# A change to a kernel

A Trainium2 kernel in raw Bass. Each change is traced through the code before it is run; then its result is given, and at the end why.

## The inputs

From the reference program:

~~~python
kernel_name = 'mk_xattn_ffn_d2_seqx_r4_d4caa7'
~~~

The reference program's inputs, by name, type and shape:

~~~text
x: float32 [32, 112, 256]
ctx_1024: float32 [32, 375, 256]
L0_xattn_Wk: float32 [256, 256]
L0_xattn_Wv: float32 [256, 256]
L0_xattn_bv: float32 [256]
L0_xattn_Wq: float32 [256, 256]
L0_xattn_bq: float32 [256]
L0_xattn_Wo: float32 [256, 256]
L0_xattn_bo: float32 [256]
L0_ffn_gate_kernel: float32 [256, 16]
L0_ffn_gate_bias: float32 [16]
L0_ffn_w_gate: float32 [16, 256, 128]
L0_ffn_w_up: float32 [16, 256, 128]
L0_ffn_w_down: float32 [16, 128, 256]
L0_ffn_sw_gate: float32 [256, 256]
L0_ffn_sw_up: float32 [256, 256]
L0_ffn_sw_down: float32 [256, 256]
L1_xattn_Wq: float32 [256, 256]
L1_xattn_bq: float32 [256]
L1_xattn_Wk: float32 [256, 256]
L1_xattn_bk: float32 [256]
L1_xattn_Wv: float32 [256, 256]
L1_xattn_bv: float32 [256]
L1_xattn_Wo: float32 [256, 256]
L1_xattn_bo: float32 [256]
L1_ffn_ew: float32 [6, 3]
L1_ffn_act_w: float32 [6]
L1_ffn_We: float32 [20, 256, 256]
L1_ffn_be: float32 [20, 256]
L1_ffn_Wq: float32 [6, 256, 256]
L1_ffn_Wk: float32 [6, 256, 256]
L1_ffn_Wv: float32 [6, 256, 256]
L1_ffn_Wo: float32 [6, 256, 256]
L1_ffn_ln_g: float32 [256]
L1_ffn_ln_b: float32 [256]
~~~

## The kernel

This version passes the check below. Parts that the changes do not touch are left out, as marked.

~~~python
from contextlib import ExitStack
import concourse.bass as bass
import numpy as np
from concourse import mybir
ALU = mybir.AluOpType
ACT = mybir.ActivationFunctionType
AX = mybir.AxisListType.X
F32 = mybir.dt.float32
I32 = mybir.dt.int32
P = 128
B, S, D = 32, 112, 256
SC = 375
NT, CT = 3, 125
NB = 4
T = NB * S
G = B // NB
DC = D // P
E, M = 16, 128
NG, GE = 4, 4
XH, XD = 16, 16
NODES, PREV = 6, 5
FH, FD = 8, 32
STRIPS = 4
L0_EPS, DAG_EPS = 1e-5, 1e-6
MASKED = -1e30
DAG = []
_at = 0
for _c in range(NODES):
# ... lines 29 to 36 stand in the diff
    with ExitStack() as ctx:
        def sb(name, shape, dt=F32):
            return ctx.enter_context(nc.sbuf_tensor(name, shape, dt))
        def sem(name):
# ... lines 41 to 52 stand in the diff
        f_kk = sb("f_kk", [P, NODES, DC, D])
        f_vv = sb("f_vv", [P, NODES, DC, D])
        f_wo = sb("f_wo", [P, NODES, DC, D])
        ident = sb("ident", [P, P])
        causal = sb("causal", [S, S])
        earlier = sb("earlier", [S, E * E])
        later_n = sb("later_n", [S, E])
        gbias = sb("gbias", [S, E])
        bias0 = sb("bias0", [S, D])
        bo1 = sb("bo1", [S, D])
        ln_g = sb("ln_g", [S, D])
        ln_b = sb("ln_b", [S, D])
        half_mask = sb("half_mask", [P, 2])
# ... lines 66 to 78 stand in the diff
            n = int(np.prod(shape))
            v = arena[:, at[0]:at[0] + n]
            at[0] += n
            assert at[0] <= ARENA, at[0]
            names = "abcd"[:len(shape)]
# ... lines 84 to 93 stand in the diff
        shared_at = at[0]
        pr0 = cut(NB, SC)
        qT, oT = cut(DC, T), cut(DC, T)
        pT0 = cut(2, NT * S)
        at[0] = shared_at
        sig, choice = cut(NB, E), cut(NB, E)
        pmax, padd = cut(NB * NG, 2), cut(NB * NG, 2)
        gscore = cut(NB * NG)
        gless, glink = cut(NB, NG * NG), cut(NB, NG * NG)
        grank, gback = cut(NB, NG), cut(NB, NG)
        rank, back = cut(NB, E), cut(NB, E)
        comb, csum = cut(NB, E), cut(NB)
        less = cut(NB, E * E)
        combT = cut(T)
        th, inter = cut(2, T), cut(2, T)
# ... lines 109 to 125 stand in the diff
        RING = 8
        nmax, nbias = sb("nmax", [S, RING, NB]), sb("nbias", [S, RING, NB])
        rsum, rinv = sb("rsum", [S, RING, NB]), sb("rinv", [S, RING, NB])
        setup_loaded = sem("setup_loaded")
        fused = sem("fused")
        fused_copied = sem("fused_copied")
        loaded = sem("loaded")
        inputs_used = sem("inputs_used")
# ... lines 134 to 137 left out
        q_ps, q_ready = sem("q_ps"), sem("q_ready")
        s_ps, max_ready = sem("s_ps"), sem("max_ready")
        masked = sem("masked")
        exp_done = sem("exp_done")
        t_ps, t_copied = sem("t_ps"), sem("t_copied")
        o_ps, o_ready = sem("o_ps"), sem("o_ready")
# ... lines 144 to 150 left out
        k_ps, k_ready = sem("k_ps"), sem("k_ready")
        v_ps, v_ready, v_zero = sem("v_ps"), sem("v_ready"), sem("v_zero")
        e_ps, e_ready = sem("e_ps"), sem("e_ready")
        rinv_ready, normed = sem("rinv_ready"), sem("normed")
        node_ready = sem("node_ready")
        fin_ps = sem("fin_ps")
        result = sem("result")
        stored = sem("stored")
        go_pe, go_act, go_dve, go_pool = sem("go_pe"), sem("go_act"), sem("go_dve"), sem("go_pool")
        per_iteration = [
            setup_loaded, fused, fused_copied, loaded, inputs_used, vec, norm_ready, turned, xnT_ready,
            q_ps, q_ready, s_ps, max_ready, masked, exp_done, t_ps, t_copied, o_ps, o_ready, out_ps,
            bias_added, logit_ps, sig_ready, comb_ready, combT_ps, combT_ready, gu_ps, th_ready, h1_done,
            h2_done, cb_ps, inter_ready, down_ps, k_ps, k_ready, v_ps, v_ready, v_zero, e_ps, e_ready,
            rinv_ready, normed, node_ready, fin_ps, result, stored,
# ... lines 166 to 177 stand in the diff
                for s in per_iteration:
                    sp.sem_clear(s)
                for s in (go_pe, go_act, go_dve, go_pool):
                    sp.sem_inc(s, 1)
            n = [0]
            def load(dst, src):
                n[0] += 16
                sp.dma_start(dst, src).then_inc(setup_loaded, 16)
            load(wq0[:], rows(a["L0_xattn_Wq"]))
            load(wk0[:], rows(a["L0_xattn_Wk"]))
            load(wv0[:], rows(a["L0_xattn_Wv"]))
            load(wo0[:], rows(a["L0_xattn_WoT"]))
            for i in range(NODES):
                load(weT[:, i], rows(a["L1_ffn_WeT"][DAG[i][1][1]]))
                load(weT[:, NODES + i], rows(a["L1_ffn_WeT"][DAG[i][2][1]]))
                load(f_edge[:, i], rows(a["L1_ffn_We"][DAG[i][0][1]]))
                load(wkv[:, i], rows(a["L1_ffn_Wk"][i]))
                load(wkv[:, NODES + i], rows(a["L1_ffn_Wv"][i]))
                load(f_wq[:, i], rows(a["L1_ffn_Wq"][i]))
                load(f_wo[:, i], rows(a["L1_ffn_Wo"][i]))
            load(x_wq[:], rows(a["L1_xattn_WqT"]))
            load(x_wk[:], rows(a["L1_xattn_WkT"]))
            load(x_wv[:], rows(a["L1_xattn_WvT"]))
            load(x_wo[:], rows(a["L1_xattn_WoT"]))
            load(gatek[:], rows(a["L0_ffn_gate_kernel"]))
# ... lines 203 to 229 left out
            sp.wait_ge(setup_loaded, n[0])
            counts["setup"] = n[0]
            def load_group(g):
                sp.dma_start(xg[0:S], a["x"][bass.ds(g * T, T), :].rearrange("(b s) d -> s b d", s=S)).then_inc(loaded, 16)
                for b in range(NB):
                    sp.dma_start(ctxg[0:CT, b], a["ctx"][bass.ds((g * NB + b) * SC, SC), :].rearrange(
                        "(t p) d -> p t d", p=CT)).then_inc(loaded, 16)
                sp.dma_start(ctxT[:], a["ctxT"][:, bass.ds(g * NB * SC, NB * SC)].rearrange(
                    "(c p) s -> p c s", p=P)).then_inc(loaded, 16)
            def store_group(g, dst, src):
                sp.wait_ge(result, 2)
                sp.dma_start(dst[bass.ds(g * T, T), :].rearrange("(b s) d -> s b d", s=S), src[0:S]).then_inc(stored, 16)
                sp.wait_ge(stored, 16)
            LOADS = 16 * (2 + NB)
            sp.wait_ge(result, 1)
            load_group(0)
            sp.wait_ge(loaded, LOADS)
            release()
            with sp.Fori(0, G - 1) as g:
                sp.wait_ge(inputs_used, 1)
                load_group(g + 1)
                store_group(g, x2_dram, xn)
                sp.wait_ge(loaded, LOADS)
                release()
            store_group(G - 1, x2_dram, xn)
            def load_group2(g):
                sp.dma_start(yg[0:S], x2_dram[bass.ds(g * T, T), :].rearrange("(b s) d -> s b d", s=S)).then_inc(loaded, 16)
                for c in range(DC):
# ... lines 258 to 270 stand in the diff
        def _(pe):
            mm = nc.tensor.matmul
            pe.wait_ge(setup_loaded, counts["setup"])
            jobs = [(wq0, wk0), (wv0, wo0)] + [(weT[:, i], wkv[:, i]) for i in range(2 * NODES)]
            for i, (lhsT, rhs) in enumerate(jobs):
                if i >= 8:
                    pe.wait_ge(fused_copied, i - 7)
                for o in range(DC):
                    for c in range(DC):
                        last = mm(bank[i % 8][:, o * D:(o + 1) * D], lhsT[:, c, o * P:(o + 1) * P], rhs[:, c, :],
# ... lines 281 to 284 left out
            for o in range(DC):
                for c in range(DC):
                    mm(bank[i % 8][:, o:o + 1], wk0[:, c, o * P:(o + 1) * P], raw_bq0[:, c:c + 1],
                       start=(c == 0), stop=(c == DC - 1))
            for k in range(2 * NODES):
# ... lines 290 to 300 left out
            def go():
                pe.wait_ge(go_pe, 1)
                pe.sem_clear(go_pe)
            def turn(k):
                for b in range(NB):
                    pe.wait_ge(norm_ready, NB * k + b + 1)
                    for c in range(DC):
                        src = (xn if phase == 1 else yn)[0:S, b, c * P:(c + 1) * P]
                        last = nc.tensor.transpose(bank[c][:, b * S:(b + 1) * S], src, ident[0:S, 0:S])
                last.then_inc(turned, 1)
            def project(bank0, w, xT, done):
                for o in range(DC):
                    for c in range(DC):
                        last = mm(bank[bank0 + o][:, 0:T], w[:, c, o * P:(o + 1) * P], xT[:, c, :],
                                  start=(c == 0), stop=(c == DC - 1))
                    last.then_inc(done, 1)
            def project_tokens(bank0, xT, w, done):
                for b in range(NB):
                    for c in range(DC):
                        last = mm(bank[bank0 + b // 2][0:S, (b % 2) * D:(b % 2 + 1) * D],
                                  xT[:, c, b * S:(b + 1) * S], w[:, c, :], start=(c == 0), stop=(c == DC - 1))
                    if b % 2:
                        last.then_inc(done, 1)
            phase = 1
            with pe.Fori(0, G):
# ... lines 326 to 329 left out
                pe.wait_ge(q_ready, DC)
                for b in range(NB):
# ... lines 332 to 334 left out
                    last.then_inc(s_ps, 1)
                for i in range(NB + 1):
                    if i < NB:
                        pe.wait_ge(exp_done, i + 1)
                        if i >= 2:
                            pe.wait_ge(t_copied, i - 1)
# ... lines 341 to 343 left out
                        last.then_inc(t_ps, 1)
                    if i >= 1:
                        b = i - 1
                        pe.wait_ge(t_copied, b + 1)
# ... lines 348 to 351 left out
                        last.then_inc(o_ps, 1)
# ... lines 353 to 361 left out
                for k in range(E + 3):
                    if k < E + 2:
# ... lines 364 to 367 left out
                        for w, bk in ((w_gate, 4), (w_up, 6)):
                            for c in range(DC):
                                last = mm(bank[bk + k % 2][:, 0:T], w[:, k, c, :], xnT[:, c, :],
                                          start=(c == 0), stop=(c == DC - 1))
                        last.then_inc(gu_ps, 1)
                    if k == 1:
                        pe.wait_ge(comb_ready, 1)
                        for b in range(NB):
                            last = nc.tensor.transpose(bank[3][0:E, b * S:(b + 1) * S], comb[0:S, b, :], ident[0:S, 0:S])
                        last.then_inc(combT_ps, 1)
                    if 2 <= k < E + 2:
# ... lines 379 to 381 left out
                        mm(bank[2 + k % 2][:, 0:T], ident[0:E, k - 2:k - 1].to_broadcast([E, P]), combT[0:E, :],
                           start=True, stop=True).then_inc(cb_ps, 1)
                    if k >= 1:
                        pe.wait_ge(inter_ready, k)
                        for b in range(NB):
                            last = mm(bank[b // 2][0:S, (b % 2) * D:(b % 2 + 1) * D],
# ... lines 388 to 455 stand in the diff
                for b in range(NB):
                    for c in range(DC):
                        last = nc.tensor.transpose(bank[2 + b // 2][0:S, (b % 2) * D + c * P:(b % 2) * D + (c + 1) * P],
                                                   node[NODES][:, c, b * S:(b + 1) * S], ident[:, :])
                    if b % 2:
                        last.then_inc(fin_ps, 1)
        @block.scalar
        def _(act):
            def go():
                act.wait_ge(go_act, 1)
                act.sem_clear(go_act)
            def take_turned(k, dst):
                act.wait_ge(turned, k + 1)
                for c in range(DC):
                    nc.scalar.activation(dst[:, c, :], bank[c][:, 0:T], ACT.Identity).then_inc(xnT_ready, 1)
            with act.Fori(0, G):
                go()
                take_turned(0, xnT)
                for o in range(DC):
                    act.wait_ge(q_ps, o + 1)
                    nc.scalar.activation(qT[:, o, :], bank[2 + o][:, 0:T], ACT.Identity,
                                         bias=bq0[:, o:o + 1]).then_inc(q_ready, 1)
                for b in range(NB):
                    act.wait_ge(max_ready, b + 1)
                    nc.scalar.activation(pr0[0:S, b, :], bank[4 + b][0:S, 0:SC], ACT.Exp, bias=nbias[:, 0, b:b + 1],
                                         scale=float(D) ** -0.5, accum_out=rsum[:, 0, b:b + 1]).then_inc(exp_done, 1)
                act.wait_ge(o_ps, NB)
                for c in range(DC):
                    nc.scalar.activation(oT[:, c, :], bank[2 + c][:, 0:T], ACT.Identity).then_inc(o_ready, 1)
                take_turned(1, xnT)
                act.wait_ge(logit_ps, 1)
                nc.scalar.activation(sig[0:S], bank[2][0:S, 0:NB * E].rearrange("p (b e) -> p b e", b=NB),
                                     ACT.Tanh, scale=0.5).then_inc(sig_ready, 1)
                for k in range(E + 2):
                    act.wait_ge(gu_ps, k + 1)
                    if k >= 2:
# ... lines 492 to 541 stand in the diff
            chain = [0]
            def link(ins):
                chain[0] += 1
                ins.then_inc(vec, 1)
                dve.wait_ge(vec, chain[0])
            def go():
                dve.wait_ge(go_dve, 1)
                dve.sem_clear(go_dve)
                chain[0] = 0
            def layernorm(dst, src, eps, k):
                if k:
                    dve.wait_ge(norm_ready, NB * k)
                for b in range(NB):
                    last = V.bn_stats(stats[:, b, :], src[0:S, b, :])
                link(last)
                for b in range(NB):
                    last = V.bn_aggr(mv[:, b, :], stats[:, b, :])
                link(last)
                link(V.tensor_scalar(rs_v[:], mv[:, :, 1], eps, None, ALU.add))
                link(V.tensor_single_scalar(rs_y[:].bitcast(I32), rs_v[:].bitcast(I32), 1, ALU.arith_shift_right))
                link(V.tensor_scalar(rs_y[:].bitcast(I32), rs_y[:].bitcast(I32), -1.0, float(0x5F3759DF), ALU.mult, ALU.add))
                for _ in range(4):
                    link(V.tensor_tensor(rs_t[:], rs_v[:], rs_y[:], ALU.mult))
                    link(V.scalar_tensor_tensor(rs_t[:], rs_t[:], -0.5, rs_y[:], ALU.mult, ALU.mult))
                    link(V.scalar_tensor_tensor(rs_y[:], rs_t[:], 1.5, rs_y[:], ALU.add, ALU.mult))
                for b in range(NB):
                    V.tensor_scalar(dst[0:S, b, :], src[0:S, b, :], mv[:, b, 0:1], rs_y[:, b:b + 1],
# ... lines 569 to 575 stand in the diff
                dve.wait_ge(fused, i + 1)
                V.tensor_copy(dst, bank[i % 8][:, :].rearrange("p (c n) -> p c n", c=DC)).then_inc(fused_copied, 1)
            i = len(dsts)
            dve.wait_ge(fused, i + 1)
            V.tensor_copy(bq0[:], bank[i % 8][:, 0:DC])
            for k in range(2):
                last = V.tensor_tensor(be_kv[:, k], bank[i % 8][:, 2 + k * NODES * DC:2 + (k + 1) * NODES * DC].rearrange(
                    "p (n c) -> p n c", c=DC), ewc[:, :, 1 + k:2 + k].to_broadcast([P, NODES, DC]), ALU.mult)
            last.then_inc(fused_copied, 1)
            dve.wait_ge(fused, i + 2)
            V.tensor_tensor(bias0[:], bank[(i + 1) % 8][0:S, 0:D], bias0[:], ALU.add).then_inc(result, 1)
            def route():
                s64 = choice[0:S]
                link(V.tensor_scalar(s64, sig[0:S], 0.5, 0.5, ALU.mult, ALU.add))
                link(V.tensor_tensor(s64, s64, gbias[:].unsqueeze(1).to_broadcast([S, NB, E]), ALU.add))
                quads = s64.rearrange("p b (g h w) -> p (b g) h w", g=NG, h=2)
                V.tensor_tensor(pmax[0:S], quads[:, :, :, 0], quads[:, :, :, 1], ALU.max)
                link(V.tensor_tensor(padd[0:S], quads[:, :, :, 0], quads[:, :, :, 1], ALU.add))
                link(V.tensor_tensor(gscore[0:S], pmax[0:S, :, 0], pmax[0:S, :, 1], ALU.add))
# ... lines 595 to 621 left out
                V.scalar_tensor_tensor(comb[0:S], comb[0:S], 2.5, csum[0:S].unsqueeze(2).to_broadcast([S, NB, E]),
                                       ALU.mult, ALU.mult).then_inc(comb_ready, 1)
            with dve.Fori(0, G):
                go()
                layernorm(xn, xg, L0_EPS, 0)
                for b in range(NB):
                    dve.wait_ge(s_ps, b + 1)
                    link(V.tensor_reduce(nmax[:, 0, b:b + 1], bank[4 + b][0:S, 0:SC], axis=AX, op=ALU.max))
                    V.tensor_scalar(nbias[:, 0, b:b + 1], nmax[:, 0, b:b + 1], -float(D) ** -0.5, None,
                                    ALU.mult).then_inc(max_ready, 1)
                for b in range(NB):
                    dve.wait_ge(t_ps, b + 1)
                    if b >= 2:
                        dve.wait_ge(o_ps, b - 1)
                    V.tensor_copy(pT0[0:CT, b % 2, :], bank[b % 2][0:CT, 0:NT * S]).then_inc(t_copied, 1)
                dve.wait_ge(exp_done, NB)
# ... lines 638 to 643 left out
                last.then_inc(inputs_used, 1)
                dve.wait_ge(inputs_used, 1)
# ... lines 646 to 648 left out
                for k in range(E + 2):
# ... lines 650 to 652 left out
                    V.scalar_tensor_tensor(h1[:, k % 2, :], th[:, k % 2, :], 1.0, bank[4 + k % 2][:, 0:T],
                                           ALU.add, ALU.mult).then_inc(h1_done, 1)
# ... lines 655 to 657 left out
                    if k < 2:
                        V.scalar_tensor_tensor(inter[:, k % 2, :], h1[:, k % 2, :], 0.5, bank[6 + k % 2][:, 0:T],
                                               ALU.mult, ALU.mult).then_inc(inter_ready, 1)
                    else:
                        V.scalar_tensor_tensor(h2[:, k % 2, :], h1[:, k % 2, :], 0.5, bank[6 + k % 2][:, 0:T],
                                               ALU.mult, ALU.mult).then_inc(h2_done, 1)
                        dve.wait_ge(h2_done, k - 1)
                        dve.wait_ge(cb_ps, k - 1)
                        V.tensor_tensor(inter[:, k % 2, :], h2[:, k % 2, :], bank[2 + k % 2][:, 0:T], ALU.mult).then_inc(inter_ready, 1)
                    if k == 0:
                        dve.wait_ge(combT_ps, 1)
                        V.tensor_copy(combT[0:E, :], bank[3][0:E, 0:T]).then_inc(combT_ready, 1)
                dve.wait_ge(down_ps, E + 2)
# ... lines 671 to 711 stand in the diff
                    dve.wait_ge(v_ps, h + 1)
                    for par in range(2):
# ... lines 714 to 747 stand in the diff
                V.tensor_tensor(x3[0:S], yn[0:S], x3[0:S], ALU.add).then_inc(result, 2)
        @block.gpsimd
        def _(pool):
            def go():
                pool.wait_ge(go_pool, 1)
                pool.sem_clear(go_pool)
            def rows_add(dst, src, bias, done):
                nc.gpsimd.tensor_tensor(dst[0:S], src[0:S], bias[:].unsqueeze(1).to_broadcast([S, NB, D]),
                                        ALU.add).then_inc(done, 1)
# ... lines 757 to 762 stand in the diff
                rows_add(x3, yg, bo1, bias_added)
                for n, *_ in X + [s for f in F for s in f]:
                    if n == len(X):
                        pool.wait_ge(norm_ready, 2 * NB)
                        rows_add(x3, x3, ln_b, bias_added)
                    pool.wait_ge(rinv_ready, n + 1)
# ... lines 769 to 777 stand in the diff
    f = {k: np.asarray(v) for k, v in inputs.items()}
    def t(w):
        return np.swapaxes(w, -1, -2)
    def col(b):
        return t(b.reshape(*b.shape[:-1], DC, P))
    x = f["x"].reshape(B * S, D)
    ctx = f["ctx_1024"].reshape(B * SC, D)
# ... lines 785 to 790 left out
    for name in ("L0_xattn_Wo", "L1_xattn_Wq", "L1_xattn_Wk", "L1_xattn_Wv", "L1_xattn_Wo", "L1_ffn_We"):
        arrays[name + "T"] = t(f[name])
    for name in ("L0_xattn_bq", "L0_xattn_bv", "L1_xattn_bq", "L1_xattn_bk", "L1_xattn_bv"):
        arrays[name] = col(f[name])
    arrays["L1_ffn_beT"] = col(f["L1_ffn_be"])
    i = np.arange(E)
# ... lines 797 to 809 left out
~~~

## The check

Each version is built for the chip and then run in the instruction-level simulator with its race detector on. The run must end, and the outputs must be finite and agree with the reference within bounds. A version can fail by a data race, a semaphore race, a deadlock, NaN or inf, wrong values, a read of memory that it has not written, or a refusal by the build. The simulator fills memory that was never written with NaN and refuses most reads of bytes that still belong to an earlier tile. The race detector takes semaphore waits and drains, with what follows from them, as order. Queue order serves between TensorE's matmuls and transposes, except in the row-tile case below; on another engine it does not order a compute instruction's write after an earlier compute instruction's read, whatever the distance. It also counts as data races, when nothing orders them, two engines on one PSUM bank and 32-partition quadrant, reads included; two matmuls from different row tiles of one tiling mode into one bank and quadrant; and two Pool instructions in which different Q7 cores both read or both write the same 16 partitions, the cores being counted from each operand's start partition. A wait on an engine's compute instruction covers its earlier compute instructions. Most reads of SBUF or PSUM bytes last written under another tensor's name are refused, padding included.

## Change 1, to the kernel above

~~~diff
--- before.py
+++ after.py
@@ -29,8 +29,8 @@
     _n = min(_c + 1, PREV)
     DAG.append(((_c - 1, _at + _n - 1), (_c - _n, _at), (_c - _n + _n // 2, _at + _n // 2)))
     _at += _n
-X_SETS = [(c, par, j) for c in range(DC) for par in range(2) for j in range(STRIPS)]
-F_SETS = [(c, 0, j) for c in range(DC) for j in range(STRIPS)]
+X_SETS = [(c, b, par) for c in range(DC) for b in range(NB) for par in range(2)]
+F_SETS = [(c, b, 0) for c in range(DC) for b in range(NB)]
 def rows(ap):
     return ap.rearrange("(c p) n -> p c n", p=P)
 def build(nc, a, out):
@@ -41,12 +41,6 @@
             return ctx.enter_context(nc.semaphore(name))
         bank = [ctx.enter_context(nc.psum_tensor(f"bank{i}", [P, 512], F32)) for i in range(8)]
         x2_dram = nc.dram_tensor("x2_scratch", [B * S, D], F32, kind="Internal").ap()
-        score0 = sb("score0", [P, DC, D])
-        value0 = sb("value0", [P, DC, D])
-        gatek = sb("gatek", [P, DC, E])
-        w_gate = sb("w_gate", [P, E + 2, DC, M])
-        w_up = sb("w_up", [P, E + 2, DC, M])
-        w_down = sb("w_down", [P, E + 2, D])
         x_wq, x_wk, x_wv, x_wo = (sb(f"x_w{n}", [P, DC, D]) for n in "qkvo")
         f_edge = sb("f_edge", [P, NODES, DC, D])
         f_wq = sb("f_wq", [P, NODES, DC, D])
@@ -66,13 +60,13 @@
         bq0 = sb("bq0", [P, DC])
         raw_bq0, raw_bv0 = sb("raw_bq0", [P, DC]), sb("raw_bv0", [P, DC])
         bq1, bk1, bv1 = sb("bq1", [P, DC]), sb("bk1", [P, DC]), sb("bv1", [P, DC])
-        bk1_half = sb("bk1_half", [P, 2, DC])
+        bq1_half = sb("bq1_half", [P, 2, DC])
         ewc = sb("ewc", [P, NODES, 3])
         actw = sb("actw", [P, NODES])
         be_in = sb("be_in", [P, 3, NODES, DC])
         be_q = sb("be_q", [P, NODES, DC])
         be_kv = sb("be_kv", [P, 2, NODES, DC])
-        ARENA = 19000
+        ARENA = 33900
         arena = sb("arena", [P, ARENA])
         at = [0]
         def cut(*shape):
@@ -84,10 +78,17 @@
             if len(shape) == 1:
                 return v
             return v.rearrange(f"p ({' '.join(names)}) -> p {' '.join(names)}", **dict(zip(names, shape)))
+        score0 = cut(DC, D)
+        value0 = cut(DC, D)
+        gatek = cut(DC, E)
+        w_gate = cut(E + 2, DC, M)
+        w_up = cut(E + 2, DC, M)
+        w_down = cut(E + 2, D)
+        tiles_at = at[0]
         wk0, wq0, wv0, wo0 = cut(DC, D), cut(DC, D), cut(DC, D), cut(DC, D)
         weT = cut(2 * NODES, DC, D)
         wkv = cut(2 * NODES, DC, D)
-        at[0] = 0
+        at[0] = tiles_at
         xg, xn, x1, xb = cut(NB, D), cut(NB, D), cut(NB, D), cut(NB, D)
         xnT = cut(DC, T)
         ctxg, ctxT = cut(NB, NT, D), cut(DC, NB * SC)
@@ -109,17 +110,18 @@
         h1, h2 = cut(2, T), cut(2, T)
         at[0] = 0
         yg, x3 = cut(NB, D), cut(NB, D)
+        cT = cut(DC, T)
         slots_at = at[0]
         node = [cut(DC, T) for _ in range(NODES + 1)]
-        kT = cut(2, DC, T)
-        qhT, aT = cut(DC, T), cut(DC, T)
+        keys = [cut(DC, NB, STRIPS, S) for _ in range(2)]
+        qhT = cut(2, DC, T)
+        aT = cut(DC, T)
         vv = cut(2, NB, D)
-        pr, pn, sm = cut(2, NB * S), cut(2, NB * S), cut(2, NB * S)
-        SLOTS = 5
-        pT = cut(SLOTS, NB * S)
-        cT, ynT = node[1], node[2]
-        at[0] = slots_at + 4 * DC * T
-        yn = cut(NB, D)
+        pr, pn, sm = cut(2, STRIPS * S), cut(2, STRIPS * S), cut(2, STRIPS * S)
+        SLOTS = 3
+        pT = cut(SLOTS, STRIPS * S)
+        ynT = cut(DC, T)
+        yn, yr = cut(NB, D), cut(NB, D)
         stats = sb("stats", [S, NB, 6])
         mv = sb("mv", [S, NB, 2])
         rs_v, rs_y, rs_t = sb("rs_v", [S, NB]), sb("rs_y", [S, NB]), sb("rs_t", [S, NB])
@@ -166,12 +168,8 @@
         ]
         counts = {}
         block = ctx.enter_context(nc.Block())
-        def heads(sets, base, mask):
-            return [(base + i, *s) for i, s in enumerate(sets)]
-        X = heads(X_SETS, 0, True)
-        F = [heads(F_SETS, len(X_SETS) + c * len(F_SETS), False) for c in range(NODES)]
-        NX = len(X_SETS) // STRIPS
-        NF = len(F_SETS) // STRIPS
+        X = [(i, *s) for i, s in enumerate(X_SETS)]
+        F = [[(len(X) + c * len(F_SETS) + i, *s) for i, s in enumerate(F_SETS)] for c in range(NODES)]
         @block.sync
         def _(sp):
             def release():
@@ -258,13 +256,17 @@
                     sp.dma_start(cT[:, c].rearrange("p (b s) -> p b s", b=NB),
                                  a["ctxT"][c * P:(c + 1) * P, bass.ds(g * NB * SC, NB * SC)].rearrange(
                                      "p (b s) -> p b s", b=NB)[:, :, 0:S]).then_inc(loaded, 16)
+            release()
+            sp.wait_ge(result, 1)
+            LOADS2 = 16 * (1 + DC)
             load_group2(0)
-            sp.wait_ge(loaded, 48)
+            sp.wait_ge(loaded, LOADS2)
             release()
             with sp.Fori(0, G - 1) as g:
+                sp.wait_ge(inputs_used, 1)
+                load_group2(g + 1)
                 store_group(g, out, x3)
-                load_group2(g + 1)
-                sp.wait_ge(loaded, 48)
+                sp.wait_ge(loaded, LOADS2)
                 release()
             store_group(G - 1, out, x3)
         @block.tensor
@@ -388,68 +390,90 @@
                                       inter[:, (k - 1) % 2, b * S:(b + 1) * S], w_down[:, k - 1, :],
                                       start=(k == 1 and b % 2 == 0), stop=(k == E + 2), skip_group_check=True)
                         last.then_inc(down_ps, 1)
-            def attend(sets, cross):
-                first = sets[0][0]
-                for i in range(len(sets) + 4):
-                    if i < len(sets):
-                        n, c, par, j = sets[i]
-                        if i >= 4:
-                            pe.wait_ge(masked if cross else exp_done, n - 3)
-                        rows_ = slice(32 * j, 32 * j + 32)
-                        for b in range(NB):
-                            last = mm(bank[j][0:S, b * S:(b + 1) * S], qhT[rows_, c, b * S:(b + 1) * S],
-                                      kT[rows_, par, c, b * S:(b + 1) * S], start=True, stop=True)
-                        last.then_inc(s_ps, 1)
-                    if 0 <= i - 3 < len(sets):
-                        n = first + i - 3
-                        pe.wait_ge(normed, n + 1)
-                        if n >= 2:
-                            pe.wait_ge(t_copied, n - 1)
-                        for b in range(NB):
-                            last = nc.tensor.transpose(bank[4 + n % 2][0:S, b * S:(b + 1) * S],
-                                                       pn[0:S, n % 2, b * S:(b + 1) * S], ident[0:S, 0:S])
-                        last.then_inc(t_ps, 1)
-                    if i >= 7 and (i - 4) % STRIPS == STRIPS - 1:
-                        n, c, par, _ = sets[i - 4]
-                        pe.wait_ge(t_copied, n + 1)
-                        for b in range(NB):
-                            for j in range(STRIPS):
-                                at_ = n - (STRIPS - 1) + j
-                                col = c * P + 32 * j
-                                last = mm(bank[6 + c][32 * j:32 * j + 32, b * S:(b + 1) * S],
-                                          vv[0:S, par, b, col:col + 32], pT[0:S, at_ % SLOTS, b * S:(b + 1) * S],
-                                          start=(not cross or (par == 0 and b == 0)), stop=(not cross or par == 1),
-                                          skip_group_check=True)
-                        last.then_inc(o_ps, 1)
+            def attend(sets, cross, values, after_first, draining):
+                first, c_n = sets[0][0], len(sets)
+                def scores(n, c, b, par):
+                    if n - 3 >= first:
+                        pe.wait_ge(masked if cross else exp_done, n - 2)
+                    mm(bank[n % 3][0:S, 0:T], qhT[:, par, c, b * S:(b + 1) * S],
+                       keys[after_first][:, c, b].rearrange("p j s -> p (j s)"),
+                       start=True, stop=True).then_inc(s_ps, 1)
+                def turn_probs(n):
+                    pe.wait_ge(normed, n + 1)
+                    if n:
+                        pe.wait_ge(t_copied, n)
+                    for j in range(STRIPS):
+                        last = nc.tensor.transpose(bank[3][0:S, j * S:(j + 1) * S],
+                                                   pn[0:S, n % 2, j * S:(j + 1) * S], ident[0:S, 0:S])
+                    last.then_inc(t_ps, 1)
+                def weigh(n, c, b, par):
+                    pe.wait_ge(t_copied, n + 1)
+                    for j in range(STRIPS):
+                        col = c * P + 32 * j
+                        last = mm(bank[6 + c][32 * j:32 * j + 32, b * S:(b + 1) * S],
+                                  vv[0:S, par if cross else after_first, b, col:col + 32],
+                                  pT[0:S, n % SLOTS, j * S:(j + 1) * S],
+                                  start=(par == 0), stop=(par == 1 or not cross))
+                    last.then_inc(o_ps, 1)
+                for i in range(3):
+                    scores(*sets[i])
+                values()
+                for i in range(3, c_n + 4):
+                    if i - 3 < c_n:
+                        turn_probs(first + i - 3)
+                    if i < c_n:
+                        scores(*sets[i])
+                    elif i - c_n < len(draining):
+                        draining[i - c_n]()
+                    if i >= 4:
+                        weigh(*sets[i - 4])
+            def wait_all(waits):
+                for s, n in waits:
+                    pe.wait_ge(s, n)
+            go()
             phase = 2
             with pe.Fori(0, G):
                 go()
-                project(2, x_wk, cT, k_ps)
-                project_tokens(4, cT, x_wv, v_ps)
+                project(4, x_wk, cT, k_ps)
+                project_tokens(2, cT, x_wv, v_ps)
                 turn(0)
                 pe.wait_ge(xnT_ready, DC)
-                project(6, x_wq, ynT, q_ps)
-                pe.wait_ge(q_ready, DC)
-                pe.wait_ge(k_ready, 2 * DC)
+                pe.wait_ge(k_ready, DC * STRIPS)
+                project(4, x_wq, ynT, q_ps)
+                pe.wait_ge(q_ready, 2 * DC)
                 pe.wait_ge(v_ready, 4)
-                attend(X, True)
+                attend(X, True, lambda: None, 1, [])
                 pe.wait_ge(o_ready, DC)
                 project_tokens(0, aT, x_wo, out_ps)
                 turn(1)
                 pe.wait_ge(xnT_ready, 2 * DC)
                 for c in range(NODES):
                     (nq, _), (nk, _), (nv, _) = DAG[c]
+                    def keys_chunk(c, o):
+                        src = node[DAG[c][1][0] + 1]
+                        for i in range(DC):
+                            last = mm(bank[4 + o][:, 0:T], f_kk[:, c, i, o * P:(o + 1) * P], src[:, i, :],
+                                      start=(i == 0), stop=(i == DC - 1))
+                        last.then_inc(k_ps, 1)
+                    def values():
+                        pe.wait_ge(k_ready, DC * STRIPS * (c + 2))
+                        project_tokens(4, node[nv + 1], f_vv[:, c], v_ps)
+                        pe.wait_ge(v_ready, 4 + 2 * (c + 1))
+                    def next_keys(o):
+                        def step():
+                            keys_chunk(c + 1, o)
+                        return step
                     if c:
                         pe.wait_ge(node_ready, DC * c)
-                    project(6, f_edge[:, c], node[nq + 1], e_ps)
-                    project(2, f_kk[:, c], node[nk + 1], k_ps)
-                    project_tokens(4, node[nv + 1], f_vv[:, c], v_ps)
+                    project(2, f_edge[:, c], node[nq + 1], e_ps)
+                    if c == 0:
+                        for o in range(DC):
+                            keys_chunk(0, o)
                     pe.wait_ge(e_ready, DC * (c + 1))
                     project(0, f_wq[:, c], node[c + 1], q_ps)
-                    pe.wait_ge(q_ready, DC * (c + 2))
-                    pe.wait_ge(k_ready, 2 * DC + DC * (c + 1))
-                    pe.wait_ge(v_ready, 4 + 2 * (c + 1))
-                    attend(F[c], False)
+                    pe.wait_ge(q_ready, 2 * DC + DC * (c + 1))
+                    pe.wait_ge(k_ready, DC * STRIPS * (c + 2))
+                    attend(F[c], False, values, c % 2, [next_keys(0), next_keys(1)] if c < NODES - 1 else [])
                     pe.wait_ge(o_ready, DC * (c + 2))
                     project(0, f_wo[:, c], aT, out_ps)
                 pe.wait_ge(node_ready, DC * NODES)
@@ -492,50 +516,59 @@
                         act.wait_ge(h1_done, k - 1)
                     nc.scalar.activation(th[:, k % 2, :], bank[4 + k % 2][:, 0:T], ACT.Tanh,
                                          scale=0.5).then_inc(th_ready, 1)
-            def attend(sets, cross, biases, rounds0, chunks0):
-                per_chunk = 2 if cross else 1
+            def key_strips(c, biases, scale):
+                for o in range(DC):
+                    act.wait_ge(k_ps, DC * (c + 1) + o + 1)
+                    for j in range(2):
+                        p = slice(32 * j, 32 * j + 32)
+                        nc.scalar.activation(keys[c % 2][p, o, :, j, :],
+                                             bank[4 + o][p, 0:T].rearrange("p (b s) -> p b s", b=NB), ACT.Identity,
+                                             bias=biases[p, o:o + 1], scale=scale[p] if scale is not None else 1.0
+                                             ).then_inc(k_ready, 1)
+            def attend(sets, cross, biases, after_exps):
+                per_chunk = len(sets) // DC
                 def evacuate(c):
-                    act.wait_ge(o_ps, rounds0 + per_chunk * (c + 1))
+                    act.wait_ge(o_ps, sets[(c + 1) * per_chunk - 1][0] + 1)
                     nc.scalar.activation(aT[:, c, :], bank[6 + c][:, 0:T], ACT.Identity,
                                          bias=biases[:, c:c + 1]).then_inc(o_ready, 1)
                 scale = float(XD if cross else FD) ** -0.5
-                for i, (n, _, _, j) in enumerate(sets):
+                for i, (n, _, _, _) in enumerate(sets):
                     act.wait_ge(max_ready, n + 1)
                     if n >= 2:
                         act.wait_ge(normed, n - 1)
-                    for b in range(NB):
-                        src = sm[0:S, n % 2, b * S:(b + 1) * S] if cross else bank[j][0:S, b * S:(b + 1) * S]
-                        last = nc.scalar.activation(pr[0:S, n % 2, b * S:(b + 1) * S], src, ACT.Exp,
-                                                    bias=nbias[:, n % RING, b:b + 1], scale=scale,
-                                                    accum_out=rsum[:, n % RING, b:b + 1])
+                    for j in range(STRIPS):
+                        src = sm[0:S, n % 2, j * S:(j + 1) * S] if cross else bank[n % 3][0:S, j * S:(j + 1) * S]
+                        last = nc.scalar.activation(pr[0:S, n % 2, j * S:(j + 1) * S], src, ACT.Exp,
+                                                    bias=nbias[:, n % RING, j:j + 1], scale=scale,
+                                                    accum_out=rsum[:, n % RING, j:j + 1])
                     last.then_inc(exp_done, 1)
-                    if i == STRIPS * per_chunk + 3:
+                    if i == per_chunk + 3 and i < len(sets) - 1:
                         evacuate(0)
+                after_exps()
+                if per_chunk + 3 >= len(sets) - 1:
+                    evacuate(0)
                 evacuate(1)
+            go()
             with act.Fori(0, G):
                 go()
-                for o in range(DC):
-                    act.wait_ge(k_ps, o + 1)
-                    for par in range(2):
-                        nc.scalar.activation(kT[:, par, o, :], bank[2 + o][:, 0:T], ACT.Identity,
-                                             scale=half_mask[:, par:par + 1],
-                                             bias=bk1_half[:, par, o:o + 1]).then_inc(k_ready, 1)
+                key_strips(-1, bk1, None)
                 take_turned(0, ynT)
                 for o in range(DC):
                     act.wait_ge(q_ps, o + 1)
-                    nc.scalar.activation(qhT[:, o, :], bank[6 + o][:, 0:T], ACT.Identity,
-                                         bias=bq1[:, o:o + 1]).then_inc(q_ready, 1)
-                attend(X, True, bv1, 0, 0)
+                    for par in range(2):
+                        nc.scalar.activation(qhT[:, par, o, :], bank[4 + o][:, 0:T], ACT.Identity,
+                                             scale=half_mask[:, par:par + 1],
+                                             bias=bq1_half[:, par, o:o + 1]).then_inc(q_ready, 1)
+                attend(X, True, bv1, lambda: None)
                 take_turned(1, node[0])
+                def node_keys(c):
+                    key_strips(c, be_kv[:, 0, c], ewc[:, c, 1:2])
+                node_keys(0)
                 for c in range(NODES):
                     for o in range(DC):
-                        act.wait_ge(k_ps, DC * (c + 1) + o + 1)
-                        nc.scalar.activation(kT[:, 0, o, :], bank[2 + o][:, 0:T], ACT.Identity,
-                                             scale=ewc[:, c, 1:2], bias=be_kv[:, 0, c, o:o + 1]).then_inc(k_ready, 1)
-                    for o in range(DC):
                         act.wait_ge(q_ps, DC * (c + 1) + o + 1)
-                        nc.scalar.activation(qhT[:, o, :], bank[o][:, 0:T], ACT.Identity).then_inc(q_ready, 1)
-                    attend(F[c], False, be_kv[:, 1, c], NX + NF * c, 0)
+                        nc.scalar.activation(qhT[:, 0, o, :], bank[o][:, 0:T], ACT.Identity).then_inc(q_ready, 1)
+                    attend(F[c], False, be_kv[:, 1, c], (lambda: node_keys(c + 1)) if c < NODES - 1 else (lambda: None))
         @block.vector
         def _(dve):
             V = nc.vector
@@ -569,7 +602,7 @@
                                     ALU.subtract, ALU.mult).then_inc(norm_ready, 1)
             dve.wait_ge(setup_loaded, counts["setup"])
             for par in range(2):
-                V.tensor_scalar(bk1_half[:, par, :], bk1[:], half_mask[:, par:par + 1], None, ALU.mult)
+                V.tensor_scalar(bq1_half[:, par, :], bq1[:], half_mask[:, par:par + 1], None, ALU.mult)
             V.tensor_tensor(be_q[:], be_in[:, 0], ewc[:, :, 0:1].to_broadcast([P, NODES, DC]), ALU.mult)
             dsts = [score0[:], value0[:]] + [f_kk[:, i] for i in range(NODES)] + [f_vv[:, i] for i in range(NODES)]
             for i, dst in enumerate(dsts):
@@ -671,41 +704,56 @@
                 for h in range(2):
                     V.tensor_tensor(xn[0:S, 2 * h:2 * h + 2, :], bank[h][0:S, :].rearrange("p (b d) -> p b d", b=2),
                                     x1[0:S, 2 * h:2 * h + 2, :], ALU.add).then_inc(result, 1)
-            def attend(sets, cross):
+            def key_strips(c, o, biases, scale):
+                dve.wait_ge(k_ps, DC * (c + 1) + o + 1)
+                for j in range(2, STRIPS):
+                    p = slice(32 * j, 32 * j + 32)
+                    V.tensor_scalar(keys[c % 2][p, o, :, j, :],
+                                    bank[4 + o][p, 0:T].rearrange("p (b s) -> p b s", b=NB),
+                                    scale[p] if scale is not None else 1.0, biases[p, o:o + 1],
+                                    ALU.mult, ALU.add).then_inc(k_ready, 1)
+            def attend(sets, cross, values, draining):
                 scale = float(XD if cross else FD) ** -0.5
-                first = sets[0][0]
-                for i in range(len(sets) + 3):
-                    if i < len(sets):
-                        n, _, _, j = sets[i]
+                first, c_n = sets[0][0], len(sets)
+                for i in range(c_n + 3):
+                    if i >= 3:
+                        n = first + i - 3
+                        dve.wait_ge(t_ps, n + 1)
+                        if n >= SLOTS:
+                            dve.wait_ge(o_ps, n - SLOTS + 1)
+                        V.tensor_copy(pT[0:S, n % SLOTS, :], bank[3][0:S, 0:T]).then_inc(t_copied, 1)
+                    if i < c_n:
+                        n = sets[i][0]
                         dve.wait_ge(s_ps, n + 1)
                         if n >= RING:
                             dve.wait_ge(max_ready, n - RING + 1)
-                        src = bank[j][0:S, 0:T].rearrange("p (b s) -> p b s", b=NB)
+                        src = bank[n % 3][0:S, 0:T].rearrange("p (j s) -> p j s", j=STRIPS)
                         if cross:
                             if n >= 2:
                                 dve.wait_ge(exp_done, n - 1)
-                            smv = sm[0:S, n % 2, :].rearrange("p (b s) -> p b s", b=NB)
-                            V.tensor_tensor(smv, src, causal[:].unsqueeze(1).to_broadcast([S, NB, S]),
+                            smv = sm[0:S, n % 2, :].rearrange("p (j s) -> p j s", j=STRIPS)
+                            V.tensor_tensor(smv, src, causal[:].unsqueeze(1).to_broadcast([S, STRIPS, S]),
                                             ALU.add).then_inc(masked, 1)
                             dve.wait_ge(masked, n + 1)
                             src = smv
                         link(V.tensor_reduce(nmax[:, n % RING, :], src, axis=AX, op=ALU.max))
                         V.tensor_scalar(nbias[:, n % RING, :], nmax[:, n % RING, :], -scale, None,
                                         ALU.mult).then_inc(max_ready, 1)
-                    if 0 <= i - 1 < len(sets):
+                    elif i - c_n < len(draining):
+                        draining[i - c_n]()
+                    if 0 <= i - 1 < c_n:
                         n = first + i - 1
                         dve.wait_ge(exp_done, n + 1)
                         if n >= RING:
                             dve.wait_ge(normed, n - RING + 1)
                         V.reciprocal(rinv[:, n % RING, :], rsum[:, n % RING, :]).then_inc(rinv_ready, 1)
-                    if 0 <= i - 3 < len(sets):
-                        n = first + i - 3
-                        dve.wait_ge(t_ps, n + 1)
-                        if n >= SLOTS:
-                            dve.wait_ge(o_ps, (n - SLOTS) // STRIPS + 1)
-                        V.tensor_copy(pT[0:S, n % SLOTS, :], bank[4 + n % 2][0:S, 0:T]).then_inc(t_copied, 1)
+                    if i == 2 and values is not None:
+                        values()
+            go()
             with dve.Fori(0, G):
                 go()
+                for o in range(DC):
+                    key_strips(-1, o, bk1, None)
                 layernorm(yn, yg, L0_EPS, 0)
                 dve.wait_ge(v_zero, 1)
                 for h in range(2):
@@ -714,34 +762,42 @@
                         halves = "p (s w d) -> p s w d"
                         V.tensor_copy(
                             vv[0:S, par, 2 * h:2 * h + 2, :].rearrange("p b n -> p (b n)").rearrange(halves, w=2, d=XD)[:, :, par, :],
-                            bank[4 + h][0:S, :].rearrange(halves, w=2, d=XD)[:, :, par, :]).then_inc(v_ready, 1)
-                attend(X, True)
+                            bank[2 + h][0:S, :].rearrange(halves, w=2, d=XD)[:, :, par, :]).then_inc(v_ready, 1)
+                attend(X, True, None, [])
                 dve.wait_ge(bias_added, 1)
                 for h in range(2):
                     dve.wait_ge(out_ps, h + 1)
                     last = V.tensor_tensor(x3[0:S, 2 * h:2 * h + 2, :], bank[h][0:S, :].rearrange("p (b d) -> p b d", b=2),
                                            x3[0:S, 2 * h:2 * h + 2, :], ALU.add)
-                link(last)
+                last.then_inc(inputs_used, 1)
+                dve.wait_ge(inputs_used, 1)
                 layernorm(yn, x3, L0_EPS, 1)
+                def node_keys(c, o):
+                    return lambda: key_strips(c, o, be_kv[:, 0, c], ewc[:, c, 1:2])
                 for c in range(NODES):
                     for o in range(DC):
                         dve.wait_ge(e_ps, DC * c + o + 1)
-                        V.tensor_scalar(node[c + 1][:, o, :], bank[6 + o][:, 0:T], ewc[:, c, 0:1], be_q[:, c, o:o + 1],
+                        V.tensor_scalar(node[c + 1][:, o, :], bank[2 + o][:, 0:T], ewc[:, c, 0:1], be_q[:, c, o:o + 1],
                                         ALU.mult, ALU.add).then_inc(e_ready, 1)
-                    for h in range(2):
-                        dve.wait_ge(v_ps, 2 * (c + 1) + h + 1)
-                        V.tensor_scalar(vv[0:S, 0, 2 * h:2 * h + 2, :], bank[4 + h][0:S, :].rearrange("p (b d) -> p b d", b=2),
-                                        ewc[0:S, c, 2:3], None, ALU.mult).then_inc(v_ready, 1)
-                    attend(F[c], False)
+                    if c == 0:
+                        node_keys(0, 0)()
+                        node_keys(0, 1)()
+                    def values(c=c):
+                        for h in range(2):
+                            dve.wait_ge(v_ps, 2 * (c + 1) + h + 1)
+                            V.tensor_scalar(vv[0:S, c % 2, 2 * h:2 * h + 2, :],
+                                            bank[4 + h][0:S, :].rearrange("p (b d) -> p b d", b=2),
+                                            ewc[0:S, c, 2:3], None, ALU.mult).then_inc(v_ready, 1)
+                    attend(F[c], False, values, [node_keys(c + 1, 0), node_keys(c + 1, 1)] if c < NODES - 1 else [])
                     for o in range(DC):
                         dve.wait_ge(out_ps, 2 + DC * c + o + 1)
                         V.scalar_tensor_tensor(node[c + 1][:, o, :], bank[o][:, 0:T], actw[:, c:c + 1], node[c + 1][:, o, :],
                                                ALU.mult, ALU.add).then_inc(node_ready, 1)
                 for h in range(2):
                     dve.wait_ge(fin_ps, h + 1)
-                    last = V.tensor_copy(yg[0:S, 2 * h:2 * h + 2, :], bank[2 + h][0:S, :].rearrange("p (b d) -> p b d", b=2))
+                    last = V.tensor_copy(yr[0:S, 2 * h:2 * h + 2, :], bank[2 + h][0:S, :].rearrange("p (b d) -> p b d", b=2))
                 link(last)
-                layernorm(yn, yg, DAG_EPS, 2)
+                layernorm(yn, yr, DAG_EPS, 2)
                 dve.wait_ge(norm_ready, 3 * NB)
                 dve.wait_ge(bias_added, 2)
                 link(V.tensor_tensor(yn[0:S], yn[0:S], ln_g[:].unsqueeze(1).to_broadcast([S, NB, D]), ALU.mult))
@@ -757,6 +813,10 @@
             with pool.Fori(0, G):
                 go()
                 rows_add(xb, xg, bias0, bias_added)
+            go()
+            for k in keys:
+                last = nc.gpsimd.memset(k[:], 0.0)
+            last.then_inc(result, 1)
             with pool.Fori(0, G):
                 go()
                 nc.gpsimd.memset(vv[0:S], 0.0).then_inc(v_zero, 1)
@@ -769,9 +829,9 @@
                     if n >= 2:
                         pool.wait_ge(t_ps, n - 1)
                     nc.gpsimd.tensor_tensor(
-                        pn[0:S, n % 2, :].rearrange("p (b s) -> p b s", b=NB),
-                        pr[0:S, n % 2, :].rearrange("p (b s) -> p b s", b=NB),
-                        rinv[:, n % RING, :].unsqueeze(2).to_broadcast([S, NB, S]), ALU.mult).then_inc(normed, 1)
+                        pn[0:S, n % 2, :].rearrange("p (j s) -> p j s", j=STRIPS),
+                        pr[0:S, n % 2, :].rearrange("p (j s) -> p j s", j=STRIPS),
+                        rinv[:, n % RING, :].unsqueeze(2).to_broadcast([S, STRIPS, S]), ALU.mult).then_inc(normed, 1)
 def kernel(**inputs):
     from concourse import bacc
     from concourse.bass_utils import run_bass_kernel_spmd
~~~

### Trace

1. Hunks in diff order.
- X_SETS/F_SETS become (c, b, par): 16 cross sets, 8 per node.
- score0, value0, gatek, w_gate, w_up and w_down move into the arena, now 33900 floats; bk1_half becomes bq1_half.
- Phase 2 gets its own cT, ynT, yn and yr, two `keys` tiles, qhT with two halves, and SLOTS 3.
- SP gains an extra `release()` and `sp.wait_ge(result, 1)` between phases, and loads group g+1 early behind `inputs_used`.
- PE `attend` is rewritten: scores in banks 0–2, transposes in bank 3, sums in 6 and 7, keys and values in 4 and 5.
- ACT and DVE share the key strips through k_ready.
- PE, ACT, DVE and Pool each gain one `go()` before phase 2; Pool then clears `keys` and increments `result`.

2. Space. The moved weights are 512+512+32+4608+4608+4608 = 14880 floats, and 19000+14880 = 33880, so growth is 20 floats (80 bytes). Setup needs 14880+2048+6144+6144 = 29216. Phase 2, from offset 0, sums to 28096. Each is below 33900. The full SBUF total cannot be formed from the printed lines, and growth is small.

3. Do the zeros of `keys` exist before use? The score matmul contracts all 128 rows, while ACT and DVE fill only strip j of rows 32j to 32j+31. Pool's `memset(k[:], 0.0)` covers both tiles, and `last.then_inc(result, 1)` leads through SP's wait, the load and the second release to `go_act` and `go_dve`. Later fills hit the same diagonal blocks, so the other zeros stay. Phase 1 readers of those bytes are finished through `store_group(G - 1, x2_dram, xn)`. Closed.

4. Key strips. For c=-1, ACT and DVE wait k_ps 1 and 2; for c=0 they wait 3 and 4; for c=5, 13 and 14. Each round gives 2·2 increments from each engine, eight in all; PE waits 8, then 16, up to 56. The next round starts only after later k_ps increments that PE itself issues past its wait, so no partial later round can fill a count. ACT reads quadrants 0 and 1 of bank 4+o, DVE quadrants 2 and 3. The PSUM page of the Trainium skill states that different quadrants of one bank may be accessed at once. Closed.

5. Score banks. Set n uses bank n%3; set 3 reuses bank 0 after `masked` ≥ 1 in the cross case, or `exp_done` ≥ n-2 in a node, which follows DVE's max_ready. At a node's start, banks 0 and 1 held q (closed by q_ready) and 2 and 3 held the edge (closed by e_ready). At the cross start, banks 2 and 3 held values (v_ready 4) and 0 and 1 the transposes (xnT_ready 2). Bank 3 is rewritten after t_copied ≥ n. Closed.

6. Could the pipeline stall? PE issues scores 0–2; DVE passes i=0,1,2 with s_ps 1,2,3 and handles `values()`; PE then waits normed 1, which needs rinv_ready 1, issued by DVE at i=1. At DVE i=3, t_ps 1 follows PE's first transpose. pT slot 0 is reused at n=3 after o_ps 1, which PE gives at i=4, before transpose 3 at i=6. In a node, the i values 8 and 9 send the next keys; ACT takes them after its eight exps and evacuates bank 6 afterwards. Nothing waits in a circle here.

7. Accumulation. Cross sets run b0 par0, b0 par1, b1 par0: `start=(par == 0)` clears a quadrant of the bank only after the former b group is complete. Node sets always start. Key indices alternate: cross uses keys[1], node 0 keys[0], and node c+1 writes the other tile while node c reads. The next key source is node[0] for nodes 0–4 and node[1] for node 5, both final by then. Closed.

8. Early loads. yg and cT are rewritten after `inputs_used`, which follows bias_added 1 (Pool's read of yg), DVE's own layernorm and out_ps (PE past cT). The node aliases are gone, and the final transpose goes to yr. `loaded` reaches 48 before the release clears it. Closed.

9. The go handshake between phases. After the last store SP runs `release()`, adding 1 to go_pe, go_act, go_dve and go_pool. PE meets its lone `go()`: `pe.wait_ge(go_pe, 1)`, `pe.sem_clear(go_pe)`, then the `go()` inside the loop. SP meanwhile runs `sp.wait_ge(result, 1)`, `load_group2(0)`, `sp.wait_ge(loaded, LOADS2)` and a second `release()`, which adds 1 to go_pe again. Does anything place PE's clear before that second add? `result` is raised only by Pool, after Pool's own go. `loaded` is raised only by the DMAs.

10. Following it: PE, ACT and DVE send nothing between their lone go and the loop's go. If PE is late, SP's second add raises go_pe to 2, one clear sets it to 0, and the loop's go never sees its release. The architecture page of the Trainium skill states that the engines run in parallel and synchronize only through semaphores, so the microseconds of DMA are not an order.

11. Does the same hold for ordinary iterations? There SP waits `result` ≥ 2 from DVE's last instruction, reached only through work by PE, ACT and Pool after their clears, so those rounds are ordered. The first release has no earlier go to clear. Only the new extra round lacks replies, for go_pe, go_act and go_dve; go_pool is covered by the memset's increment.

12. Weighing: banks, counts, slots and loads close. The inserted round leaves three clears unordered with SP's next increment on every schedule. Likely timing would let values come out right, but the race detector counts waits and not durations. The forecast is a semaphore race on the go semaphores; loss of a release, hence a hang, is only possible under unlucky timing.

Verdict before the run: it fails with a semaphore race (chance of passing: 10 in 100).

### Result

The version was refused by the build.

~~~text
AssertionError: ran out of SBUF while allocating tensor rinv (dt.float32[112, 8, 4]); need 128B, have 64B (base=229280, top=229344)
  line 867, in kernel: build(nc, aps, out)
  line 130, in build: rsum, rinv = sb("rsum", [S, RING, NB]), sb("rinv", [S, RING, NB])
  line 39, in sb: return ctx.enter_context(nc.sbuf_tensor(name, shape, dt))
~~~

## Trying a fix

The build stops at line 130: `rinv` needs 128 B and only 64 B remain below top 229344. The change sets `ARENA = 33900`, 135600 bytes per partition, adding 20 floats to the old 19000 plus the 14880 moved floats; `bq1_half` replaces `bk1_half` at equal size. Step 2 called that growth small and left the total open. No layout needs it. Setup ends at 29216, phase 2 at 28096, and phase 1 at 14880 + 11064 + 5620 = 31564, its `pr0` branch being shorter. An arena of 31600 suffices and frees 9200 bytes. The repair must also supply what steps 9 and 10 miss: only Pool has work in the extra round, yet `release()` raises go_pe, go_act and go_dve, whose clears nothing orders before the second release. Signalling Pool alone removes that.

~~~diff
--- before.py
+++ after.py
@@ -67,5 +67,5 @@
         be_q = sb("be_q", [P, NODES, DC])
         be_kv = sb("be_kv", [P, 2, NODES, DC])
-        ARENA = 33900
+        ARENA = 31600
         arena = sb("arena", [P, ARENA])
         at = [0]
@@ -257,5 +257,6 @@
                                  a["ctxT"][c * P:(c + 1) * P, bass.ds(g * NB * SC, NB * SC)].rearrange(
                                      "p (b s) -> p b s", b=NB)[:, :, 0:S]).then_inc(loaded, 16)
-            release()
+            sp.sem_clear(result)
+            sp.sem_inc(go_pool, 1)
             sp.wait_ge(result, 1)
             LOADS2 = 16 * (1 + DC)
@@ -431,5 +432,4 @@
                 for s, n in waits:
                     pe.wait_ge(s, n)
-            go()
             phase = 2
             with pe.Fori(0, G):
@@ -549,5 +549,4 @@
                     evacuate(0)
                 evacuate(1)
-            go()
             with act.Fori(0, G):
                 go()
@@ -750,5 +749,4 @@
                     if i == 2 and values is not None:
                         values()
-            go()
             with dve.Fori(0, G):
                 go()
~~~

The arena holds its largest layout, 31564 floats, and leaves room for `rinv`. SP clears `result` before waking Pool; Pool clears go_pool, fills `keys` and raises `result`, and only then does SP release all four engines once. `loaded` was already cleared by the last release of phase 1, and the full release clears the rest. The remaining risk is a fault in the rewritten pipeline, or in left-out lines, which the refused build has hidden; the counts and banks recounted here close. Chance of passing: 83 in 100.

The patched version passed the check.

The run confirms that the build accepts the arena at 31600 floats and that the single Pool signal between the phases leaves nothing the check objects to; it was not run on a chip. The patch cures the refusal. It gives up no overlap. Of the change it takes back only the extra full release with the three lone `go()` calls, and spare room: 36 floats remain in the arena. The signal edits were not tested alone, so the race that they address was shown by no run.

## Why change 1 failed

The deciding rule comes from the message: every allocation must end at or below its top. Before the change the sum held narrowly. Undoing the growth of 80 bytes, or 96 if each tensor is rounded to 32, shows that the earlier kernel had only 16 bytes to spare, or 32 with rounding. The arena is reserved at its declared size, not at the size that its `cut` calls use.

On a chip. The build refuses this version, so no program exists and nothing reaches a chip.

The trace in hindsight. Step 2 went wrong: "The full SBUF total cannot be formed from the printed lines, and growth is small." Every `sb(...)` call up to `rinv` is printed, in the kernel or the diff. Without `rinv` they sum to 53114 floats, 212456 bytes; with it, to 212584. The Trainium skill's SBUF page gives 224 KiB less 16 KiB of scratch, 212992 bytes. Only 408 bytes remain before any rounding or further reservation, so a growth of 80 bytes was not safely small. The exact shortfall also depends on rounding and reserves that are not printed, but the tightness was visible. The arena figures in step 2 are right, but they leave out phase 1, whose layout of 31564 floats is the largest.

Steps 9 to 12 describe a second fault, which the code supports but no run reported, because the refusal comes first. The verdict therefore named a failure other than the one that stopped the version. The patched version lacks that race too: `sp.sem_inc(go_pool, 1)` signals Pool alone, and the lone `go()` calls of the other three engines are gone.

To carry over. When tiles move into a hand-sized arena in a kernel that nearly fills SBUF, subtract the bytes removed from the bytes added and total every allocation against the limit. A net growth of 80 bytes can be enough for a refusal.
